# A change to a kernel

A Trainium2 kernel in raw Bass. Each change is traced through the code before it is run; then its result is given, and at the end why.

## The kernel

This version passes the check below.

~~~python
import concourse.bass as bass
from concourse import mybir
from contextlib import ExitStack
def metaformer_kernel(nc, x, ln0_g, ln0_b, ln1_g, ln1_b, ln2_g, ln2_b,
                      W_out, W_whiten, W_key, W_recep, W_value,
                      W_ffn, V_ffn, bn_gamma, bn_beta, out):
    f32, f32r, i32 = mybir.dt.float32, mybir.dt.float32r, mybir.dt.int32
    ALU, ACT, AX = mybir.AluOpType, mybir.ActivationFunctionType, mybir.AxisListType
    B, C, H, Wd = x.shape
    T = H * Wd
    N = 512
    NT = B * T // N
    TPB = T // N
    HB = W_key.shape[0] // C
    L = 32
    CPT = N // L
    NC = T // L
    BLK = N // C
    WARM = 14
    TOL = 2.0 ** -21
    G = 2
    GC = NC // G
    GT = TPB // G
    LN_EPS = 1e-5
    KAPPA = (1.0 + LN_EPS) ** -0.5
    EPS0 = LN_EPS * 1e-6 / (1.0 + LN_EPS)
    x_d = x.rearrange("b c h w -> b c (h w)")
    out_d = out.rearrange("b c h w -> b c (h w)")
    xp_d = nc.dram_tensor("x_prime", (C, NT * N), f32, kind="Internal").ap()
    wx_d = nc.dram_tensor("w_x", (C, NT * N), f32, kind="Internal").ap()
    ctx = ExitStack()
    with ctx:
        def sb(name, cols, dt=f32, rows=C):
            return ctx.enter_context(nc.sbuf_tensor(name, [rows, cols], dt))
        def sem(name):
            return ctx.enter_context(nc.semaphore(name))
        def sems(name, n):
            return [sem(f"{name}{i}") for i in range(n)]
        ident = sb("ident", C)
        center = sb("center", C)
        neg_half = sb("neg_half", BLK)
        vecs = sb("vecs", 8)
        g1, b1, g2, b2, gamma, beta = (vecs[:, k:k + 1] for k in range(2, 8))
        ln0_rows = sb("ln0_rows", 2 * N)
        g0_row, b0_row = ln0_rows[:, 0:N], ln0_rows[:, N:2 * N]
        hid_bias = sb("hid_bias", HB + 1)
        key_hi, key_lo = sb("key_hi", HB * C, f32r), sb("key_lo", HB * C, f32r)
        rec_hi, rec_lo = sb("rec_hi", C, f32r), sb("rec_lo", C, f32r)
        wf_T = sb("wf_T", C)
        value_T = sb("value_T", HB * C)
        small_T = sb("small_T", 4 * C)
        out_T, rec_T, ffn_T, V_T = (small_T[:, k * C:(k + 1) * C] for k in range(4))
        y2_hi, y2_lo = sb("y2_hi", N, f32r), sb("y2_lo", N, f32r)
        wx_even = sb("wx_even", T)
        arena = sb("arena", 44 * N)
        wx_buf = [wx_even[:, :], arena[:, 0:T]]
        arena_at = [0]
        def tile(n=1):
            at = arena_at[0]
            arena_at[0] += n
            return [arena[:, (at + k) * N:(at + k + 1) * N] for k in range(n)]
        x_in = tile(8)
        (xn,), (xg,), (u,) = (tile() for _ in range(3))
        t0, t1 = tile(2), tile(2)
        (sg,), (y1,), (gate,), (y2,) = (tile() for _ in range(4))
        xt = tile(4)
        relu = tile(HB)
        hid = tile(HB)
        recep = tile(2)
        (rkv,) = tile()
        xp = tile(2)
        (wn,) = tile()
        wx = tile(2)
        assert arena_at[0] <= 44
        stage = arena[:, T:T + 3 * 4 * N]
        LNS = ("0", "1", "2", "e")
        st = {k: sb(f"st{k}", BLK * 6) for k in LNS}
        mv = {k: sb(f"mv{k}", BLK * 2) for k in LNS}
        veps = {k: sb(f"veps{k}", BLK) for k in LNS}
        rs = {k: sb(f"rs{k}", BLK) for k in LNS}
        shift0 = sb("shift0", BLK)
        bn_parts = sb("bn_parts", NT * 6)
        bn_mv = sb("bn_mv", 2)
        bn_small = sb("bn_small", 3)
        bn_scale = sb("bn_scale", 1)
        bn_bias = sb("bn_bias", 1)
        warm_y = sb("warm_y", NC)
        start_y = sb("start_y", NC)
        pre = sb("pre", NC)
        diff = pre
        agree = sb("agree", B)
        agree_all = sb("agree_all", 1)
        agree_f = sb("agree_f", 1, rows=1)
        agree_i = sb("agree_i", 1, i32, rows=1)
        banks = [ctx.enter_context(nc.psum_tensor(f"bank{k}", [C, N], f32)) for k in range(8)]
        p_x, p_u, p_xp, p_wx, p_ha, p_hb, p_y2, p_kv = banks
        p_hid = (p_hb, p_ha, p_y2, p_hb)
        weights_in, pool_prep, dve_prep, pe_prep = (sem(n) for n in ("weights_in", "pool_prep", "dve_prep", "pe_prep"))
        x_loaded = sems("x_loaded", 8)
        xp_stored = sems("xp_stored", 2)
        wx_stored = sems("wx_stored", 2)
        var_ok = {k: sem(f"var{k}_ok") for k in LNS}
        mv_part = {k: sem(f"mv{k}_part") for k in LNS}
        aggr_turn = sem("aggr_turn")
        shift0_ok, u_ok, y2_ok, wn_ok, y2_lo_ok, rkv_ok, t1_ok, xt_ok, bn_ok = (
            sem(n) for n in ("shift0_ok", "u_ok", "y2_ok", "wn_ok", "y2_lo_ok", "rkv_ok", "t1_ok", "xt_ok", "bn_ok"))
        rs_ok = {k: sem(f"rs{k}_ok") for k in LNS}
        xg_ok, t0_ok, gate_ok, xp_ok = (sem(n) for n in ("xg_ok", "t0_ok", "gate_ok", "xp_ok"))
        hid_ok, sg_ok, y1_ok, xn_ok, y2_hi_ok, recep_ok, relu_ok, wx_ok = (
            sem(n) for n in ("hid_ok", "sg_ok", "y1_ok", "xn_ok", "y2_hi_ok", "recep_ok", "relu_ok", "wx_ok"))
        x_tr, t1_tr, xp_tr, u_tr, y2_tr, wn_tr = (
            sem(n) for n in ("x_tr", "t1_tr", "xp_tr", "u_tr", "y2_tr", "wn_tr"))
        att_mm, rec_mm, hid_mm, kva_mm, kv_mm, wx_mm = (
            sem(n) for n in ("att_mm", "rec_mm", "hid_mm", "kva_mm", "kv_mm", "wx_mm"))
        bn_dve, bn_pool, bn_ready = sem("bn_dve"), sem("bn_pool"), sem("bn_ready")
        wx_back = sems("wx_back", 2)
        stage_in = sems("stage_in", 3)
        stage_out = sems("stage_out", 3)
        z_mm, pre_ok, y_ok = sems("z_mm", G), sems("pre_ok", G), sems("y_ok", G)
        start_ok, added, checked, checked_part, flag_mm, flag_part, flag_ok = (
            sem(n) for n in ("start_ok", "added", "checked", "checked_part", "flag_mm", "flag_part", "flag_ok"))
        seq_in, seq_out, seq_free, seq_z, seq_pre, seq_y, seq_add, seq_zero = (
            sem(n) for n in ("seq_in", "seq_out", "seq_free", "seq_z", "seq_pre", "seq_y", "seq_add", "seq_zero"))
        PREP_DMAS = 8 + 2 * BLK + 7
        LAG = 7
        FIRST = LAG + 3
        LOOP_END = (NT - FIRST) // 8 * 8
        def phase1(eng, step):
            for i in range(FIRST):
                step(0, i)
            with eng.Fori(0, LOOP_END - 7, 8) as base:
                for m in range(FIRST, FIRST + 8):
                    step(base, m)
            for i in range(FIRST + LOOP_END, NT + LAG):
                step(0, i)
        def live(base, n):
            return not isinstance(base, int) or 0 <= base + n < NT
        def wait(eng, s, count):
            if not isinstance(count, int) or count > 0:
                eng.wait_ge(s, count)
        def ring(base, m, size, each=16):
            return base * (each // size) + each * (m // size + 1)
        seq_wx = wx_even[:, 0:B * N].rearrange("c (b n) -> c b n", b=B)
        seq_xp = wx_even[:, B * N:2 * B * N].rearrange("c (b n) -> c b n", b=B)
        seq_y_buf = start_y[:, 0:B]
        seq_pre_buf = pre[:, 0:B]
        def blocks(ap):
            return ap.rearrange("p (j c) -> p j c", c=C)
        def by_block(buf):
            return buf[:, :].rearrange("p (j k) -> p j k", j=BLK)
        def per_token(ap):
            return ap.unsqueeze(2).to_broadcast([C, BLK, C])
        def by_step(buf):
            return buf.rearrange("p (t s c) -> p t s c", s=L, c=CPT)
        def group_of(buf, g, s):
            return by_step(buf)[:, g * GT:(g + 1) * GT, bass.ds(s, 1), :].rearrange("p t s c -> p (t s) c")
        def cols(ap):
            return ap.rearrange("p (t c) -> p t c", c=CPT)
        block = ctx.enter_context(nc.Block())
        @block.sync
        def _(sp):
            for k, v in enumerate((ln0_g, ln0_b, ln1_g, ln1_b, ln2_g, ln2_b, bn_gamma, bn_beta)):
                sp.dma_start(vecs[:, k:k + 1], v.rearrange("(c o) -> c o", o=1)).then_inc(weights_in, 16)
            for k, v in enumerate((ln0_g, ln0_b)):
                for j in range(BLK):
                    at = k * N + j * C
                    sp.dma_start(ln0_rows[:, at:at + C], v.partition_broadcast(C)).then_inc(weights_in, 16)
            sp.dma_start(hid[0][:, :].rearrange("p (j c) -> p j c", c=C),
                         W_key.rearrange("(j p) c -> p j c", p=C)).then_inc(weights_in, 16)
            sp.dma_start(hid[1][:, :], W_value).then_inc(weights_in, 16)
            for k, w in enumerate((W_out, W_recep, W_ffn, V_ffn)):
                sp.dma_start(hid[2][:, k * C:(k + 1) * C], w).then_inc(weights_in, 16)
            sp.dma_start(hid[3][:, 0:C], W_whiten).then_inc(weights_in, 16)
            def load_and_store(b, base, m):
                if live(base, m - 8):
                    wait(sp, xt_ok, base + m - 7)
                if live(base, m):
                    col = (base + m - b * TPB) * N
                    sp.dma_start(x_in[m % 8], x_d[b, :, bass.ds(col, N)]).then_inc(x_loaded[m % 8], 16)
                if live(base, m - 10):
                    wait(sp, xp_ok, base + m - 9)
                    sp.dma_start(xp_d[:, bass.ds((base + m - 10) * N, N)], xp[m % 2]).then_inc(xp_stored[m % 2], 16)
                if live(base, m - 12):
                    wait(sp, wx_ok, base + m - 11)
                    sp.dma_start(wx_d[:, bass.ds((base + m - 12) * N, N)], wx[m % 2])\
                      .then_inc(wx_stored[m % 2], 16)
            for m in range(16):
                load_and_store(0, 0, m)
            for b in range(B):
                if b == 2:
                    for s in wx_stored:
                        sp.wait_ge(s, 16 * TPB // 2)
                    sp.dma_start(wx_buf[0], wx_d[:, 0:T]).then_inc(wx_back[0], 16)
                with sp.Fori(max(b * TPB, 16), (b + 1) * TPB - 7, 8) as base:
                    for m in range(8):
                        load_and_store(b, base, m)
            for m in range(NT, NT + 12):
                load_and_store(B - 1, 0, m)
            for s in xp_stored + wx_stored:
                sp.wait_ge(s, 16 * NT // 2)
            sp.wait_ge(bn_ok, NT)
            sp.dma_start(wx_buf[1], wx_d[:, T:2 * T]).then_inc(wx_back[1], 16)
            SW = 4 * N
            NS = NT // 4
            def stage_load(k):
                if k >= 3:
                    sp.wait_ge(stage_out[k % 3], 16 * (k // 3))
                sp.dma_start(stage[:, (k % 3) * SW:(k % 3 + 1) * SW], xp_d[:, k * SW:(k + 1) * SW])\
                  .then_inc(stage_in[k % 3], 16)
            stage_load(0)
            stage_load(1)
            for k in range(NS):
                if k + 2 < NS:
                    stage_load(k + 2)
                sp.wait_ge(added, 4 * (k + 1))
                b, col = k // (TPB // 4), k % (TPB // 4) * SW
                sp.dma_start(out_d[b, :, col:col + SW], stage[:, (k % 3) * SW:(k % 3 + 1) * SW])\
                  .then_inc(stage_out[k % 3], 16)
                if (k + 1) % (TPB // 4) == 0 and b + 2 < B:
                    sp.wait_ge(checked, b + 1)
                    sp.dma_start(wx_buf[b % 2], wx_d[:, (b + 2) * T:(b + 3) * T]).then_inc(wx_back[b % 2], 16)
            for s in range(3):
                sp.wait_ge(stage_out[s], 16 * ((NS - 1 - s) // 3 + 1))
            sp.wait_ge(flag_ok, 1)
            ok = sp.alloc_register("sp_ok")
            sp.reg_load(ok, agree_i[0:1, 0:1])
            with sp.If_eq(ok, 0):
                with sp.Fori(0, TPB) as t:
                    for dst, src in ((seq_wx, wx_d), (seq_xp, xp_d)):
                        sp.dma_start(dst, src.rearrange("c (b n) -> c b n", b=B)[:, :, bass.ds(t * N, N)])\
                          .then_inc(seq_in, 16)
                    sp.wait_ge(seq_add, (t + 1) * N)
                    sp.dma_start(out_d.rearrange("b c n -> c b n")[:, :, bass.ds(t * N, N)], seq_xp)\
                      .then_inc(seq_out, 16)
                    sp.wait_ge(seq_out, (t + 1) * 16)
                    sp.sem_inc(seq_free, 1)
            with sp.Else():
                sp.nop()
        @block.tensor
        def _(pe):
            pe.wait_ge(weights_in, 16 * PREP_DMAS)
            pe.wait_ge(pool_prep, 3)
            for j in range(HB):
                pe.transpose(p_x[:, j * C:(j + 1) * C], hid[0][:, j * C:(j + 1) * C], ident[:, :])
                pe.transpose(p_y2[:, j * C:(j + 1) * C], hid[1][:, j * C:(j + 1) * C], ident[:, :])
                mm = pe.transpose(p_xp[:, j * C:(j + 1) * C], hid[2][:, j * C:(j + 1) * C], ident[:, :])
            mm.then_inc(pe_prep, 1)
            pe.wait_ge(dve_prep, 5)
            pe.matmul(p_u[:, 0:C], center[:, :], ffn_T, start=True, stop=True)
            pe.matmul(p_ha[:, :], hid[3][:, 0:C], sg, start=True, stop=True)
            pe.matmul(p_hb[:, 0:C], hid[3][:, 0:C], rec_T, start=True, stop=True).then_inc(pe_prep, 1)
            pe.wait_ge(dve_prep, 10)
            for j in range(HB):
                pe.matmul(p_kv[:, j:j + 1], y1[:, j * C:(j + 1) * C], b2, start=True, stop=True)
            pe.matmul(p_kv[:, HB:HB + 1], gate[:, 0:C], b2, start=True, stop=True)
            pe.matmul(p_x[:, :], center[:, :], y2, start=True, stop=True)
            pe.matmul(p_y2[:, 0:C], center[:, :], u[:, 0:C], start=True, stop=True).then_inc(pe_prep, 1)
            pe.wait_ge(dve_prep, 15)
            def turn(bank, tile):
                for j in range(BLK):
                    mm = pe.transpose(bank[:, j * C:(j + 1) * C], tile[:, j * C:(j + 1) * C], ident[:, :])
                return mm
            def mm3(bank, hi, lo, m_hi, m_lo):
                pe.matmul(bank, lo, m_hi, start=True, stop=False)
                pe.matmul(bank, hi, m_lo, start=False, stop=False)
                return pe.matmul(bank, hi, m_hi, start=False, stop=True)
            def mm_tokens(bank, tile, weights):
                for j in range(BLK):
                    mm = pe.matmul(bank[:, j * C:(j + 1) * C], tile[:, j * C:(j + 1) * C], weights,
                                   start=True, stop=True)
                return mm
            def step(base, m):
                n0, n1, n2, n3, n4, n5, n6 = (m - k for k in range(7))
                def hidden(j):
                    mm3(p_hid[j][:, :], key_hi[:, j * C:(j + 1) * C], key_lo[:, j * C:(j + 1) * C],
                        y2_hi[:, :], y2_lo[:, :]).then_inc(hid_mm, 1)
                def value(second):
                    for j in range(2 * second, 2 * second + 2):
                        wait(pe, hid_ok, 4 * (base + n4) + j + 1)
                        mm = pe.matmul(p_kv[:, :], value_T[:, j * C:(j + 1) * C], hid[j],
                                       start=(j == 0), stop=(j == HB - 1))
                    mm.then_inc(kv_mm if second else kva_mm, 1)
                if live(base, n0):
                    wait(pe, x_loaded[n0 % 8], ring(base, n0, 8))
                    wait(pe, xn_ok, base + n0)
                    turn(p_x, x_in[n0 % 8]).then_inc(x_tr, 1)
                if live(base, n3):
                    wait(pe, y2_ok, base + n3 + 1)
                    wait(pe, relu_ok, 4 * (base + n3) - 1)
                    turn(p_y2, y2).then_inc(y2_tr, 1)
                if live(base, n2):
                    wait(pe, gate_ok, base + n2 + 1)
                    if not live(base, n1):
                        wait(pe, t1_ok, base + n2)
                    mm_tokens(p_u, gate, out_T).then_inc(att_mm, 1)
                if live(base, n4):
                    wait(pe, rkv_ok, base + n4)
                    value(0)
                if live(base, n5):
                    wait(pe, xp_ok, base + n5 + 1)
                    if live(base, n5 - 2):
                        wait(pe, wx_ok, base + n5 - 1)
                    else:
                        wait(pe, mv_part["e"], 2 * (base + n5) - 1)
                    turn(p_xp, xp[n5 % 2]).then_inc(xp_tr, 1)
                if live(base, n4):
                    value(1)
                if live(base, n3):
                    wait(pe, y2_hi_ok, base + n3 + 1)
                    wait(pe, y2_lo_ok, base + n3 + 1)
                    mm3(p_ha[:, :], rec_hi[:, :], rec_lo[:, :], y2_hi[:, :], y2_lo[:, :]).then_inc(rec_mm, 1)
                    wait(pe, relu_ok, 4 * (base + n3))
                    hidden(0)
                if live(base, n1):
                    wait(pe, u_ok, base + n1 + 1)
                    wait(pe, t1_ok, base + n1)
                    turn(p_u, u).then_inc(u_tr, 1)
                if live(base, n2):
                    wait(pe, t1_ok, base + n2 + 1)
                    if live(base, n6):
                        wait(pe, wn_ok, base + n6 + 1)
                    else:
                        wait(pe, xt_ok, base + n2)
                    turn(p_wx, t1[n2 % 2]).then_inc(t1_tr, 1)
                if live(base, n3):
                    wait(pe, recep_ok, base + n3 + 1)
                    hidden(1)
                    hidden(2)
                if live(base, n6):
                    wait(pe, wn_ok, base + n6 + 1)
                    if live(base, n5):
                        wait(pe, mv_part["e"], 2 * (base + n5) + 1)
                    else:
                        wait(pe, wx_ok, base + n6)
                    turn(p_xp, wn).then_inc(wn_tr, 1)
                if live(base, n3):
                    wait(pe, relu_ok, 4 * (base + n3) + 1)
                    hidden(3)
                if live(base, n5):
                    if live(base, n2):
                        wait(pe, xt_ok, base + n2 + 1)
                    mm_tokens(p_wx, xp[n5 % 2], wf_T[:, :]).then_inc(wx_mm, 1)
            phase1(pe, step)
            def v_y(g, y):
                pe.matmul(banks[g][:, 0:GC], V_T, y, start=True, stop=True).then_inc(z_mm[g], 1)
            pe.wait_ge(bn_ok, NT)
            for b in range(B):
                done = b * (WARM + L)
                with pe.Fori(1, WARM) as w:
                    for g in range(G):
                        pe.wait_ge(y_ok[g], w + done)
                        v_y(g, warm_y[:, g * GC:(g + 1) * GC])
                pe.wait_ge(start_ok, 2 * b + 2)
                for g in range(G):
                    v_y(g, start_y[:, g * GC:(g + 1) * GC])
                with pe.Fori(1, L) as s:
                    for g in range(G):
                        pe.wait_ge(y_ok[g], s + done + WARM)
                        v_y(g, group_of(wx_buf[b % 2], g, s - 1))
            pe.wait_ge(checked, B + 1)
            pe.transpose(banks[2][0:1, 0:C], agree_all[:, :], ident[:, :]).then_inc(flag_mm, 1)
            pe.wait_ge(flag_ok, 1)
            ok = pe.alloc_register("pe_ok")
            pe.reg_load(ok, agree_i[0:1, 0:1])
            with pe.If_eq(ok, 0):
                pe.wait_ge(seq_zero, 1)
                pe.matmul(banks[3][:, 0:B], V_T, seq_y_buf, start=True, stop=True).then_inc(seq_z, 1)
                with pe.Fori(1, T) as k:
                    pe.wait_ge(seq_y, k)
                    pe.matmul(banks[3][:, 0:B], V_T, seq_y_buf, start=True, stop=True).then_inc(seq_z, 1)
            with pe.Else():
                pe.nop()
        @block.vector
        def _(dve):
            dve.wait_ge(pool_prep, 3)
            dve.wait_ge(weights_in, 16 * PREP_DMAS)
            dve.tensor_scalar(center[:, :], ident[:, :], -1.0 / C, None, ALU.add).then_inc(dve_prep, 1)
            dve.tensor_scalar(g0_row, g0_row, KAPPA, None, ALU.mult).then_inc(dve_prep, 1)
            dve.wait_ge(pe_prep, 1)
            dve.tensor_copy(sg, p_x[:, :]).then_inc(dve_prep, 1)
            dve.tensor_scalar(value_T[:, :], p_y2[:, :], 2.0, None, ALU.mult).then_inc(dve_prep, 1)
            dve.tensor_copy(small_T[:, :], p_xp[:, :]).then_inc(dve_prep, 1)
            dve.wait_ge(pe_prep, 2)
            dve.tensor_copy(wf_T[:, :], p_u[:, 0:C]).then_inc(dve_prep, 1)
            dve.tensor_copy(y1, p_ha[:, :]).then_inc(dve_prep, 1)
            dve.tensor_copy(gate[:, 0:C], p_hb[:, 0:C]).then_inc(dve_prep, 1)
            dve.tensor_scalar(y2, p_ha[:, :], g2, None, ALU.mult).then_inc(dve_prep, 1)
            dve.tensor_scalar(u[:, 0:C], p_hb[:, 0:C], g2, None, ALU.mult).then_inc(dve_prep, 1)
            dve.wait_ge(pe_prep, 3)
            dve.tensor_copy(hid_bias[:, :], p_kv[:, 0:HB + 1]).then_inc(dve_prep, 1)
            dve.tensor_copy(key_hi[:, :], p_x[:, :]).then_inc(dve_prep, 1)
            dve.tensor_copy(rec_hi[:, :], p_y2[:, 0:C]).then_inc(dve_prep, 1)
            dve.wait_ge(dve_prep, 13)
            dve.tensor_tensor(key_lo[:, :], p_x[:, :], key_hi[:, :].bitcast(f32), ALU.subtract).then_inc(dve_prep, 1)
            dve.tensor_tensor(rec_lo[:, :], p_y2[:, 0:C], rec_hi[:, :].bitcast(f32), ALU.subtract).then_inc(dve_prep, 1)
            def sums(k, tile, base, n):
                wait(dve, mv_part[k], 2 * (base + n))
                for j in range(BLK):
                    s_ = dve.bn_stats(st[k][:, 6 * j:6 * j + 6], tile[:, j * C:(j + 1) * C])
                s_.then_inc(mv_part[k], 1)
            def mean_var(k, base, n):
                wait(dve, mv_part[k], 2 * (base + n) + 1)
                wait(dve, var_ok[k], base + n)
                dve.sem_inc(aggr_turn, 1)
                for j in range(BLK):
                    s_ = dve.bn_aggr(mv[k][:, 2 * j:2 * j + 2], st[k][:, 6 * j:6 * j + 6])
                s_.then_inc(mv_part[k], 1)
            def add_eps(k, eps, base, n):
                wait(dve, mv_part[k], 2 * (base + n) + 2)
                wait(dve, rs_ok[k], base + n)
                dve.tensor_scalar(veps[k][:, :], by_block(mv[k])[:, :, 1], eps, None, ALU.add).then_inc(var_ok[k], 1)
            def scale_tokens(dst, k, src):
                return dve.tensor_tensor(blocks(dst), blocks(src), per_token(rs[k][:, :]), ALU.mult)
            def step(base, m):
                n0, n1, n2, n3, n4, n5, n6, n7 = (m - k for k in range(8))
                if live(base, n0):
                    wait(dve, x_tr, base + n0 + 1)
                    sums("0", p_x, base, n0)
                    wait(dve, shift0_ok, base + n0)
                    mean_var("0", base, n0)
                    add_eps("0", EPS0, base, n0)
                if live(base, n2):
                    wait(dve, att_mm, base + n2 + 1)
                    wait(dve, t1_tr, base + n2 - 1)
                    wait(dve, y2_ok, base + n2 - 1)
                    dve.tensor_tensor(t1[n2 % 2], p_u[:, :], t0[n2 % 2], ALU.add).then_inc(t1_ok, 1)
                if live(base, n6):
                    wait(dve, rs_ok["e"], base + n6 + 1)
                    wait(dve, wx_mm, base + n6 + 1)
                    wait(dve, wn_tr, base + n6)
                    scale_tokens(wn, "e", p_wx[:, :]).then_inc(wn_ok, 1)
                if live(base, n0):
                    wait(dve, rs_ok["0"], base + n0 + 1)
                    wait(dve, xn_ok, base + n0)
                    dve.scalar_tensor_tensor(out=shift0[:, :], in0=by_block(mv["0"])[:, :, 0], scalar=-1.0,
                                             in1=rs["0"][:, :], op0=ALU.mult, op1=ALU.mult).then_inc(shift0_ok, 1)
                if live(base, n2):
                    wait(dve, t1_ok, base + n2 + 1)
                    sums("2", t1[n2 % 2], base, n2)
                if live(base, n3):
                    wait(dve, y2_hi_ok, base + n3 + 1)
                    wait(dve, hid_mm, 4 * (base + n3))
                    dve.tensor_tensor(y2_lo[:, :], p_y2[:, :], y2_hi[:, :].bitcast(f32), ALU.subtract)\
                       .then_inc(y2_lo_ok, 1)
                if live(base, n2):
                    mean_var("2", base, n2)
                if live(base, n1):
                    wait(dve, rs_ok["1"], base + n1 + 1)
                    wait(dve, u_tr, base + n1)
                    for j in range(BLK):
                        s_ = dve.tensor_scalar(u[:, j * C:(j + 1) * C], t0[n1 % 2][:, j * C:(j + 1) * C],
                                               mv["1"][:, 2 * j:2 * j + 1], rs["1"][:, j:j + 1],
                                               ALU.subtract, ALU.mult)
                    s_.then_inc(u_ok, 1)
                if live(base, n5):
                    wait(dve, xp_tr, base + n5 + 1)
                    sums("e", p_xp, base, n5)
                if live(base, n4):
                    wait(dve, kv_mm, base + n4 + 1)
                    wait(dve, recep_ok, base + n4 + 1)
                    wait(dve, xp_ok, base + n4)
                    dve.tensor_tensor(rkv, p_kv[:, :], recep[n4 % 2], ALU.mult).then_inc(rkv_ok, 1)
                if live(base, n2):
                    add_eps("2", LN_EPS, base, n2)
                if live(base, n5):
                    mean_var("e", base, n5)
                if live(base, n2):
                    wait(dve, t1_tr, base + n2 + 1)
                    wait(dve, xp_ok, base + n2 - 3)
                    dve.scalar_tensor_tensor(out=xt[n2 % 4], in0=p_wx[:, :], scalar=2.0, in1=x_in[n2 % 8],
                                             op0=ALU.mult, op1=ALU.add).then_inc(xt_ok, 1)
                if live(base, n0):
                    wait(dve, t0_ok, base + n0 + 1)
                    sums("1", t0[n0 % 2], base, n0)
                if live(base, n7):
                    wait(dve, wx_ok, base + n7 + 1)
                    dve.bn_stats(bn_parts[:, bass.ds((base + n7) * 6, 6)], wx[n7 % 2]).then_inc(bn_ok, 1)
                if live(base, n5):
                    add_eps("e", LN_EPS, base, n5)
                if live(base, n2):
                    wait(dve, rs_ok["2"], base + n2 + 1)
                    wait(dve, y2_tr, base + n2)
                    scale_tokens(y2, "2", t1[n2 % 2]).then_inc(y2_ok, 1)
                if live(base, n0):
                    wait(dve, u_ok, base + n0)
                    mean_var("1", base, n0)
                    add_eps("1", LN_EPS, base, n0)
            phase1(dve, step)
            dve.wait_ge(bn_ok, NT)
            dve.bn_aggr(bn_mv[:, :], bn_parts[:, :]).then_inc(bn_dve, 1)
            dve.wait_ge(bn_dve, 1)
            dve.tensor_scalar(bn_small[:, 0:1], bn_mv[:, 1:2], LN_EPS, None, ALU.add).then_inc(bn_dve, 1)
            dve.wait_ge(bn_pool, 1)
            dve.tensor_tensor(bn_scale[:, :], gamma, bn_small[:, 1:2], ALU.mult).then_inc(bn_dve, 1)
            dve.wait_ge(bn_dve, 3)
            dve.tensor_tensor(bn_small[:, 2:3], bn_mv[:, 0:1], bn_scale[:, :], ALU.mult).then_inc(bn_dve, 1)
            dve.wait_ge(bn_dve, 4)
            dve.tensor_tensor(bn_bias[:, :], beta, bn_small[:, 2:3], ALU.subtract).then_inc(bn_ready, 1)
            for b in range(B):
                buf = wx_buf[b % 2]
                done = b * (WARM - 1 + L)
                y_done = b * (WARM + L)
                def argument(g, s, count):
                    dve.wait_ge(z_mm[g], count)
                    dve.scalar_tensor_tensor(out=cols(pre[:, g * GC:(g + 1) * GC]), in0=group_of(buf, g, s),
                                             scalar=bn_scale[:, 0:1], in1=cols(banks[g][:, 0:GC]),
                                             op0=ALU.mult, op1=ALU.add).then_inc(pre_ok[g], 1)
                dve.wait_ge(bn_ready, 1)
                dve.wait_ge(wx_back[b % 2], 16 * (b // 2 + 1))
                with dve.Fori(1, WARM) as w:
                    for g in range(G):
                        argument(g, w + (L - WARM), w + done)
                for g in range(G):
                    dve.wait_ge(y_ok[g], y_done + WARM)
                dve.tensor_copy(start_y[:, 1:NC], warm_y[:, 0:NC - 1]).then_inc(start_ok, 1)
                dve.memset(start_y[:, 0:1], 0.0).then_inc(start_ok, 1)
                for g in range(G):
                    argument(g, 0, done + WARM)
                with dve.Fori(1, L) as s:
                    for g in range(G):
                        argument(g, s, s + done + WARM)
                for g in range(G):
                    dve.wait_ge(y_ok[g], y_done + WARM + L)
                dve.tensor_tensor(cols(diff[:, :]), by_step(buf)[:, :, L - 1, :], cols(warm_y[:, :]), ALU.subtract)\
                   .then_inc(checked_part, 1)
                dve.wait_ge(checked_part, 4 * b + 1)
                dve.tensor_tensor(diff[:, :], diff[:, :], diff[:, :], ALU.mult).then_inc(checked_part, 1)
                dve.wait_ge(checked_part, 4 * b + 2)
                dve.tensor_scalar(diff[:, :], diff[:, :], TOL * TOL, None, ALU.is_le).then_inc(checked_part, 1)
                dve.wait_ge(checked_part, 4 * b + 3)
                dve.tensor_reduce(agree[:, b:b + 1], diff[:, :], AX.X, ALU.min).then_inc(checked, 1)
                dve.wait_ge(checked, b + 1)
                dve.nop().then_inc(checked_part, 1)
            dve.tensor_reduce(agree_all[:, :], agree[:, :], AX.X, ALU.min).then_inc(checked, 1)
            dve.wait_ge(flag_mm, 1)
            dve.tensor_reduce(agree_f[:, :], banks[2][0:1, 0:C], AX.X, ALU.min).then_inc(flag_part, 1)
            dve.wait_ge(flag_part, 1)
            dve.tensor_copy(agree_i[:, :], agree_f[:, :]).then_inc(flag_ok, 1)
            dve.wait_ge(flag_ok, 1)
            ok = dve.alloc_register("dve_ok")
            dve.reg_load(ok, agree_i[0:1, 0:1])
            with dve.If_eq(ok, 0):
                dve.memset(seq_y_buf, 0.0).then_inc(seq_zero, 1)
                with dve.Fori(0, TPB) as t:
                    with dve.Fori(0, CPT) as c:
                        with dve.Fori(0, L) as s:
                            k = t * N + c * L + s
                            dve.wait_ge(seq_in, (t + 1) * 32)
                            dve.wait_ge(seq_z, k + 1)
                            dve.scalar_tensor_tensor(out=seq_pre_buf, in0=seq_wx[:, :, bass.ds(s * CPT + c, 1)]
                                                     .rearrange("p b o -> p (b o)"),
                                                     scalar=bn_scale[:, 0:1], in1=banks[3][:, 0:B],
                                                     op0=ALU.mult, op1=ALU.add).then_inc(seq_pre, 1)
                            dve.wait_ge(seq_y, k + 1)
                            at = seq_xp[:, :, bass.ds(c * L + s, 1)].rearrange("p b o -> p (b o)")
                            dve.tensor_tensor(at, at, seq_y_buf, ALU.add).then_inc(seq_add, 1)
            with dve.Else():
                dve.nop()
        @block.scalar
        def _(act):
            act.wait_ge(dve_prep, 15)
            def step(base, m):
                n0, n1, _, n3, _, _, n6 = (m - k for k in range(7))
                def relus(blocks_):
                    for j in blocks_:
                        wait(act, hid_mm, 4 * (base + n3) + j + 1)
                        wait(act, hid_ok, 4 * (base + n3) - 3 + j)
                        act.activation(relu[j], p_hid[j][:, :], ACT.Relu,
                                       bias=hid_bias[:, j:j + 1]).then_inc(relu_ok, 1)
                def squares(blocks_):
                    for j in blocks_:
                        wait(act, relu_ok, 4 * (base + n3) + j + 1)
                        wait(act, kva_mm if j < 2 else kv_mm, base + n3)
                        act.activation(hid[j], relu[j], ACT.Square).then_inc(hid_ok, 1)
                if live(base, n3):
                    wait(act, y2_tr, base + n3 + 1)
                    wait(act, hid_mm, 4 * (base + n3))
                    act.activation(y2_hi[:, :], p_y2[:, :], ACT.Copy).then_inc(y2_hi_ok, 1)
                if live(base, n0):
                    wait(act, shift0_ok, base + n0 + 1)
                    wait(act, xg_ok, base + n0)
                    for j in range(BLK):
                        s_ = act.activation(xn[:, j * C:(j + 1) * C], p_x[:, j * C:(j + 1) * C], ACT.Identity,
                                            bias=shift0[:, j:j + 1], scale=rs["0"][:, j:j + 1])
                    s_.then_inc(xn_ok, 1)
                if live(base, n3):
                    wait(act, rec_mm, base + n3 + 1)
                    wait(act, rkv_ok, base + n3 - 1)
                    act.activation(recep[n3 % 2], p_ha[:, :], ACT.Sigmoid, bias=hid_bias[:, HB:HB + 1])\
                       .then_inc(recep_ok, 1)
                    relus((0,))
                if live(base, n1):
                    wait(act, u_tr, base + n1 + 1)
                    wait(act, gate_ok, base + n1)
                    act.activation(sg, p_u[:, :], ACT.Sigmoid, bias=b1, scale=g1).then_inc(sg_ok, 1)
                    act.activation(y1, p_u[:, :], ACT.Identity, bias=b1, scale=g1).then_inc(y1_ok, 1)
                if live(base, n3):
                    relus((1, 2))
                if live(base, n6):
                    wait(act, wn_tr, base + n6 + 1)
                    wait(act, wx_stored[n6 % 2], ring(base, n6 - 2, 2))
                    wait(act, bn_ok, base + n6 - 1)
                    act.activation(wx[n6 % 2].rearrange("p (s c) -> p c s", c=CPT),
                                   p_xp[:, :].rearrange("p (c s) -> p c s", s=L), ACT.Copy).then_inc(wx_ok, 1)
                if live(base, n3):
                    squares((0, 1, 2))
                    relus((3,))
                    squares((3,))
            phase1(act, step)
            act.wait_ge(bn_ready, 1)
            for b in range(B):
                buf = wx_buf[b % 2]
                done = b * (WARM - 1 + L)
                def state(g, dst, count):
                    act.wait_ge(pre_ok[g], count)
                    act.activation(dst, cols(pre[:, g * GC:(g + 1) * GC]), ACT.Sigmoid, bias=bn_bias[:, 0:1])\
                       .then_inc(y_ok[g], 1)
                act.wait_ge(wx_back[b % 2], 16 * (b // 2 + 1))
                if b:
                    act.wait_ge(checked, b)
                for g in range(G):
                    act.activation(cols(warm_y[:, g * GC:(g + 1) * GC]), group_of(buf, g, L - WARM), ACT.Sigmoid,
                                   bias=bn_bias[:, 0:1], scale=bn_scale[:, 0:1]).then_inc(y_ok[g], 1)
                with act.Fori(1, WARM) as w:
                    for g in range(G):
                        state(g, cols(warm_y[:, g * GC:(g + 1) * GC]), w + done)
                for g in range(G):
                    state(g, group_of(buf, g, 0), done + WARM)
                with act.Fori(1, L) as s:
                    for g in range(G):
                        state(g, group_of(buf, g, s), s + done + WARM)
            act.wait_ge(flag_ok, 1)
            ok = act.alloc_register("act_ok")
            act.reg_load(ok, agree_i[0:1, 0:1])
            with act.If_eq(ok, 0):
                with act.Fori(0, T) as k:
                    act.wait_ge(seq_pre, k + 1)
                    act.activation(seq_y_buf, seq_pre_buf, ACT.Sigmoid, bias=bn_bias[:, 0:1]).then_inc(seq_y, 1)
            with act.Else():
                act.nop()
        @block.gpsimd
        def _(pool):
            pool.memset(ident[:, :], 0.0).then_inc(pool_prep, 1)
            pool.memset(neg_half[:, :], -0.5).then_inc(pool_prep, 1)
            pool.wait_ge(pool_prep, 2)
            pool.affine_select(out=ident[:, :], in_=ident[:, :], compare_op=ALU.not_equal, fill=1.0,
                               base=0, pattern=[[-1, C]], channel_multiplier=1).then_inc(pool_prep, 1)
            pool.wait_ge(dve_prep, 15)
            def inv_root(k, readers, base, n):
                wait(pool, var_ok[k], base + n + 1)
                for s_ in readers:
                    wait(pool, s_, base + n)
                pool.tensor_tensor(rs[k][:, :], veps[k][:, :], neg_half[:, :], ALU.pow).then_inc(rs_ok[k], 1)
            def step(base, m):
                n0, n1, n2, _, n4, n5 = (m - k for k in range(6))
                if live(base, n0):
                    inv_root("0", (xn_ok,), base, n0)
                if live(base, n1):
                    inv_root("1", (u_ok,), base, n1)
                if live(base, n0):
                    wait(pool, xn_ok, base + n0 + 1)
                    wait(pool, t0_ok, base + n0)
                    pool.tensor_tensor(xg, xn, g0_row, ALU.mult).then_inc(xg_ok, 1)
                    wait(pool, xg_ok, base + n0 + 1)
                    wait(pool, t1_ok, base + n0 - 1)
                    wait(pool, u_ok, base + n0 - 1)
                    pool.tensor_tensor(t0[n0 % 2], xg, b0_row, ALU.add).then_inc(t0_ok, 1)
                if live(base, n4):
                    wait(pool, rkv_ok, base + n4 + 1)
                    wait(pool, xt_ok, base + n4 + 1)
                    wait(pool, xp_stored[n4 % 2], ring(base, n4 - 2, 2))
                    wait(pool, wx_mm, base + n4 - 1)
                    pool.tensor_tensor(xp[n4 % 2], rkv, xt[n4 % 4], ALU.add).then_inc(xp_ok, 1)
                if live(base, n2):
                    inv_root("2", (y2_ok,), base, n2)
                if live(base, n1):
                    wait(pool, sg_ok, base + n1 + 1)
                    wait(pool, y1_ok, base + n1 + 1)
                    wait(pool, att_mm, base + n1)
                    pool.tensor_tensor(gate, y1, sg, ALU.mult).then_inc(gate_ok, 1)
                if live(base, n5):
                    inv_root("e", (wn_ok,), base, n5)
            phase1(pool, step)
            pool.wait_ge(bn_dve, 2)
            pool.tensor_tensor(bn_small[:, 1:2], bn_small[:, 0:1], neg_half[:, 0:1], ALU.pow).then_inc(bn_pool, 1)
            for b in range(B):
                for g in range(G):
                    pool.wait_ge(y_ok[g], (b + 1) * (WARM + L))
                for t in range(TPB):
                    k = (b * TPB + t) // 4
                    if t % 4 == 0:
                        pool.wait_ge(stage_in[k % 3], 16 * (k // 3 + 1))
                    at = stage[:, ((k % 3) * 4 + t % 4) * N:((k % 3) * 4 + t % 4 + 1) * N]\
                        .rearrange("p (c s) -> p c s", s=L)
                    pool.tensor_tensor(at, at, wx_buf[b % 2][:, t * N:(t + 1) * N]
                                       .rearrange("p (s c) -> p c s", c=CPT), ALU.add).then_inc(added, 1)
_INS = ['x', 'L0_conv_ln0_g', 'L0_conv_ln0_b', 'L0_conv_ln1_g', 'L0_conv_ln1_b', 'L0_conv_ln2_g',
        'L0_conv_ln2_b', 'L0_conv_W_out', 'L0_conv_W_whiten', 'L0_conv_W_key', 'L0_conv_W_recep',
        'L0_conv_W_value', 'L0_ffn_W', 'L0_ffn_V', 'L0_ffn_gamma', 'L0_ffn_beta']
def kernel(**inputs):
    import numpy as np
    import concourse.bacc as bacc
    from concourse.bass_utils import run_bass_kernel_spmd
    nc = bacc.Bacc("TRN2", target_bir_lowering=False, num_devices=1)
    arrays, args = {}, []
    for name in _INS:
        a = np.ascontiguousarray(inputs[name])
        arrays[f"in_{name}"] = a
        args.append(nc.dram_tensor(f"in_{name}", a.shape, mybir.dt.from_np(a.dtype), kind="ExternalInput").ap())
    out = nc.dram_tensor("out", arrays["in_x"].shape, mybir.dt.float32, kind="ExternalOutput")
    metaformer_kernel(nc, *args, out.ap())
    r = run_bass_kernel_spmd(nc, [arrays], core_ids=[0])
    return r.results[0]["out"]
~~~

## The check

Each version is built for the chip and then run in the instruction-level simulator with its race detector on. The run must end, and the outputs must be finite and agree with the reference within bounds. A version can fail by a data race, a semaphore race, a deadlock, NaN or inf, wrong values, a read of memory that it has not written, or a refusal by the build. The simulator fills memory that was never written with NaN and refuses most reads of bytes that still belong to an earlier tile.

## Change 1, to the kernel above

~~~diff
--- before.py
+++ after.py
@@ -12,13 +12,13 @@
     NT = B * T // N
     TPB = T // N
     HB = W_key.shape[0] // C
-    L = 32
+    L = 16
     CPT = N // L
     NC = T // L
     BLK = N // C
     WARM = 14
     TOL = 2.0 ** -21
-    G = 2
+    G = 4
     GC = NC // G
     GT = TPB // G
     LN_EPS = 1e-5
@@ -73,6 +73,7 @@
         wx = tile(2)
         assert arena_at[0] <= 44
         stage = arena[:, T:T + 3 * 4 * N]
+        last_xp, last_y = wx_buf[(B - 2) % 2], wx_buf[(B - 1) % 2]
         LNS = ("0", "1", "2", "e")
         st = {k: sb(f"st{k}", BLK * 6) for k in LNS}
         mv = {k: sb(f"mv{k}", BLK * 2) for k in LNS}
@@ -84,10 +85,10 @@
         bn_small = sb("bn_small", 3)
         bn_scale = sb("bn_scale", 1)
         bn_bias = sb("bn_bias", 1)
-        warm_y = sb("warm_y", NC)
+        warm_y = [sb(f"warm_y{k}", NC) for k in range(2)]
         start_y = sb("start_y", NC)
         pre = sb("pre", NC)
-        diff = pre
+        diff = sb("diff", NC)
         agree = sb("agree", B)
         agree_all = sb("agree_all", 1)
         agree_f = sb("agree_f", 1, rows=1)
@@ -117,10 +118,15 @@
         stage_in = sems("stage_in", 3)
         stage_out = sems("stage_out", 3)
         z_mm, pre_ok, y_ok = sems("z_mm", G), sems("pre_ok", G), sems("y_ok", G)
-        start_ok, added, checked, checked_part, flag_mm, flag_part, flag_ok = (
-            sem(n) for n in ("start_ok", "added", "checked", "checked_part", "flag_mm", "flag_part", "flag_ok"))
+        start_ok, added, checked, checked_part, agreed, flag_mm, flag_part, flag_ok = (
+            sem(n) for n in ("start_ok", "added", "checked", "checked_part", "agreed", "flag_mm", "flag_part", "flag_ok"))
+        last_xp_in, last_dve, last_pool, last_out = (
+            sem(n) for n in ("last_xp_in", "last_dve", "last_pool", "last_out"))
         seq_in, seq_out, seq_free, seq_z, seq_pre, seq_y, seq_add, seq_zero = (
             sem(n) for n in ("seq_in", "seq_out", "seq_free", "seq_z", "seq_pre", "seq_y", "seq_add", "seq_zero"))
+        STAGE = 4
+        STAGES = TPB // STAGE
+        DVE_TILES = STAGE - 1
         PREP_DMAS = 8 + 2 * BLK + 7
         LAG = 7
         FIRST = LAG + 3
@@ -154,6 +160,12 @@
             return buf.rearrange("p (t s c) -> p t s c", s=L, c=CPT)
         def group_of(buf, g, s):
             return by_step(buf)[:, g * GT:(g + 1) * GT, bass.ds(s, 1), :].rearrange("p t s c -> p (t s) c")
+        def wx_in(b):
+            return 16 if b < 2 else 16 + 16 * STAGES * (b // 2)
+        def add_last(eng, t, done):
+            at = last_xp[:, t * N:(t + 1) * N].rearrange("p (c s) -> p c s", s=L)
+            eng.tensor_tensor(at, at, last_y[:, t * N:(t + 1) * N].rearrange("p (s c) -> p c s", c=CPT), ALU.add)\
+               .then_inc(done, 1)
         def cols(ap):
             return ap.rearrange("p (t c) -> p t c", c=CPT)
         block = ctx.enter_context(nc.Block())
@@ -200,8 +212,8 @@
                 sp.wait_ge(s, 16 * NT // 2)
             sp.wait_ge(bn_ok, NT)
             sp.dma_start(wx_buf[1], wx_d[:, T:2 * T]).then_inc(wx_back[1], 16)
-            SW = 4 * N
-            NS = NT // 4
+            SW = STAGE * N
+            NS = (B - 1) * STAGES
             def stage_load(k):
                 if k >= 3:
                     sp.wait_ge(stage_out[k % 3], 16 * (k // 3))
@@ -210,17 +222,25 @@
             stage_load(0)
             stage_load(1)
             for k in range(NS):
+                b, at = k // STAGES, k % STAGES * SW
                 if k + 2 < NS:
                     stage_load(k + 2)
-                sp.wait_ge(added, 4 * (k + 1))
-                b, col = k // (TPB // 4), k % (TPB // 4) * SW
-                sp.dma_start(out_d[b, :, col:col + SW], stage[:, (k % 3) * SW:(k % 3 + 1) * SW])\
+                sp.wait_ge(added, STAGE * (k + 1))
+                sp.dma_start(out_d[b, :, at:at + SW], stage[:, (k % 3) * SW:(k % 3 + 1) * SW])\
                   .then_inc(stage_out[k % 3], 16)
-                if (k + 1) % (TPB // 4) == 0 and b + 2 < B:
-                    sp.wait_ge(checked, b + 1)
-                    sp.dma_start(wx_buf[b % 2], wx_d[:, (b + 2) * T:(b + 3) * T]).then_inc(wx_back[b % 2], 16)
+                free = wx_buf[b % 2][:, at:at + SW]
+                if b + 2 < B:
+                    sp.dma_start(free, wx_d[:, (b + 2) * T + at:(b + 2) * T + at + SW]).then_inc(wx_back[b % 2], 16)
+                elif b + 2 == B:
+                    sp.dma_start(free, xp_d[:, (B - 1) * T + at:(B - 1) * T + at + SW]).then_inc(last_xp_in, 16)
+            for k in range(STAGES):
+                sp.wait_ge(last_dve, DVE_TILES * (k + 1))
+                sp.wait_ge(last_pool, (STAGE - DVE_TILES) * (k + 1))
+                sp.dma_start(out_d[B - 1, :, k * SW:(k + 1) * SW], last_xp[:, k * SW:(k + 1) * SW])\
+                  .then_inc(last_out, 16)
             for s in range(3):
                 sp.wait_ge(stage_out[s], 16 * ((NS - 1 - s) // 3 + 1))
+            sp.wait_ge(last_out, 16 * STAGES)
             sp.wait_ge(flag_ok, 1)
             ok = sp.alloc_register("sp_ok")
             sp.reg_load(ok, agree_i[0:1, 0:1])
@@ -349,7 +369,7 @@
                 with pe.Fori(1, WARM) as w:
                     for g in range(G):
                         pe.wait_ge(y_ok[g], w + done)
-                        v_y(g, warm_y[:, g * GC:(g + 1) * GC])
+                        v_y(g, warm_y[b % 2][:, g * GC:(g + 1) * GC])
                 pe.wait_ge(start_ok, 2 * b + 2)
                 for g in range(G):
                     v_y(g, start_y[:, g * GC:(g + 1) * GC])
@@ -357,7 +377,7 @@
                     for g in range(G):
                         pe.wait_ge(y_ok[g], s + done + WARM)
                         v_y(g, group_of(wx_buf[b % 2], g, s - 1))
-            pe.wait_ge(checked, B + 1)
+            pe.wait_ge(agreed, B + 1)
             pe.transpose(banks[2][0:1, 0:C], agree_all[:, :], ident[:, :]).then_inc(flag_mm, 1)
             pe.wait_ge(flag_ok, 1)
             ok = pe.alloc_register("pe_ok")
@@ -496,6 +516,9 @@
             dve.tensor_tensor(bn_small[:, 2:3], bn_mv[:, 0:1], bn_scale[:, :], ALU.mult).then_inc(bn_dve, 1)
             dve.wait_ge(bn_dve, 4)
             dve.tensor_tensor(bn_bias[:, :], beta, bn_small[:, 2:3], ALU.subtract).then_inc(bn_ready, 1)
+            def all_agree(b):
+                dve.wait_ge(checked, b + 1)
+                dve.tensor_reduce(agree[:, b:b + 1], diff[:, :], AX.X, ALU.min).then_inc(agreed, 1)
             for b in range(B):
                 buf = wx_buf[b % 2]
                 done = b * (WARM - 1 + L)
@@ -506,32 +529,30 @@
                                              scalar=bn_scale[:, 0:1], in1=cols(banks[g][:, 0:GC]),
                                              op0=ALU.mult, op1=ALU.add).then_inc(pre_ok[g], 1)
                 dve.wait_ge(bn_ready, 1)
-                dve.wait_ge(wx_back[b % 2], 16 * (b // 2 + 1))
+                dve.wait_ge(wx_back[b % 2], wx_in(b))
                 with dve.Fori(1, WARM) as w:
                     for g in range(G):
                         argument(g, w + (L - WARM), w + done)
                 for g in range(G):
                     dve.wait_ge(y_ok[g], y_done + WARM)
-                dve.tensor_copy(start_y[:, 1:NC], warm_y[:, 0:NC - 1]).then_inc(start_ok, 1)
+                dve.tensor_copy(start_y[:, 1:NC], warm_y[b % 2][:, 0:NC - 1]).then_inc(start_ok, 1)
                 dve.memset(start_y[:, 0:1], 0.0).then_inc(start_ok, 1)
                 for g in range(G):
                     argument(g, 0, done + WARM)
                 with dve.Fori(1, L) as s:
                     for g in range(G):
                         argument(g, s, s + done + WARM)
-                for g in range(G):
-                    dve.wait_ge(y_ok[g], y_done + WARM + L)
-                dve.tensor_tensor(cols(diff[:, :]), by_step(buf)[:, :, L - 1, :], cols(warm_y[:, :]), ALU.subtract)\
-                   .then_inc(checked_part, 1)
-                dve.wait_ge(checked_part, 4 * b + 1)
-                dve.tensor_tensor(diff[:, :], diff[:, :], diff[:, :], ALU.mult).then_inc(checked_part, 1)
-                dve.wait_ge(checked_part, 4 * b + 2)
-                dve.tensor_scalar(diff[:, :], diff[:, :], TOL * TOL, None, ALU.is_le).then_inc(checked_part, 1)
-                dve.wait_ge(checked_part, 4 * b + 3)
-                dve.tensor_reduce(agree[:, b:b + 1], diff[:, :], AX.X, ALU.min).then_inc(checked, 1)
-                dve.wait_ge(checked, b + 1)
-                dve.nop().then_inc(checked_part, 1)
-            dve.tensor_reduce(agree_all[:, :], agree[:, :], AX.X, ALU.min).then_inc(checked, 1)
+                if b:
+                    all_agree(b - 1)
+            for g in range(G):
+                dve.wait_ge(y_ok[g], B * (WARM + L))
+            for k in range(STAGES):
+                dve.wait_ge(last_xp_in, 16 * (k + 1))
+                for t in range(DVE_TILES):
+                    add_last(dve, k * STAGE + t, last_dve)
+            all_agree(B - 1)
+            dve.wait_ge(agreed, B)
+            dve.tensor_reduce(agree_all[:, :], agree[:, :], AX.X, ALU.min).then_inc(agreed, 1)
             dve.wait_ge(flag_mm, 1)
             dve.tensor_reduce(agree_f[:, :], banks[2][0:1, 0:C], AX.X, ALU.min).then_inc(flag_part, 1)
             dve.wait_ge(flag_part, 1)
@@ -615,15 +636,15 @@
                     act.wait_ge(pre_ok[g], count)
                     act.activation(dst, cols(pre[:, g * GC:(g + 1) * GC]), ACT.Sigmoid, bias=bn_bias[:, 0:1])\
                        .then_inc(y_ok[g], 1)
-                act.wait_ge(wx_back[b % 2], 16 * (b // 2 + 1))
-                if b:
-                    act.wait_ge(checked, b)
+                act.wait_ge(wx_back[b % 2], wx_in(b))
+                if b > 1:
+                    act.wait_ge(checked, b - 1)
                 for g in range(G):
-                    act.activation(cols(warm_y[:, g * GC:(g + 1) * GC]), group_of(buf, g, L - WARM), ACT.Sigmoid,
+                    act.activation(cols(warm_y[b % 2][:, g * GC:(g + 1) * GC]), group_of(buf, g, L - WARM), ACT.Sigmoid,
                                    bias=bn_bias[:, 0:1], scale=bn_scale[:, 0:1]).then_inc(y_ok[g], 1)
                 with act.Fori(1, WARM) as w:
                     for g in range(G):
-                        state(g, cols(warm_y[:, g * GC:(g + 1) * GC]), w + done)
+                        state(g, cols(warm_y[b % 2][:, g * GC:(g + 1) * GC]), w + done)
                 for g in range(G):
                     state(g, group_of(buf, g, 0), done + WARM)
                 with act.Fori(1, L) as s:
@@ -683,17 +704,33 @@
             phase1(pool, step)
             pool.wait_ge(bn_dve, 2)
             pool.tensor_tensor(bn_small[:, 1:2], bn_small[:, 0:1], neg_half[:, 0:1], ALU.pow).then_inc(bn_pool, 1)
+            def check(b):
+                if b:
+                    pool.wait_ge(agreed, b)
+                pool.tensor_tensor(cols(diff[:, :]), by_step(wx_buf[b % 2])[:, :, L - 1, :], cols(warm_y[b % 2][:, :]),
+                                   ALU.subtract).then_inc(checked_part, 1)
+                pool.wait_ge(checked_part, 2 * b + 1)
+                pool.tensor_tensor(diff[:, :], diff[:, :], diff[:, :], ALU.mult).then_inc(checked_part, 1)
+                pool.wait_ge(checked_part, 2 * b + 2)
+                pool.tensor_scalar(diff[:, :], diff[:, :], TOL * TOL, None, ALU.is_le).then_inc(checked, 1)
             for b in range(B):
                 for g in range(G):
                     pool.wait_ge(y_ok[g], (b + 1) * (WARM + L))
-                for t in range(TPB):
-                    k = (b * TPB + t) // 4
-                    if t % 4 == 0:
-                        pool.wait_ge(stage_in[k % 3], 16 * (k // 3 + 1))
-                    at = stage[:, ((k % 3) * 4 + t % 4) * N:((k % 3) * 4 + t % 4 + 1) * N]\
-                        .rearrange("p (c s) -> p c s", s=L)
-                    pool.tensor_tensor(at, at, wx_buf[b % 2][:, t * N:(t + 1) * N]
-                                       .rearrange("p (s c) -> p c s", c=CPT), ALU.add).then_inc(added, 1)
+                if b < B - 1:
+                    check(b)
+                    for t in range(TPB):
+                        k = (b * TPB + t) // STAGE
+                        if t % STAGE == 0:
+                            pool.wait_ge(stage_in[k % 3], 16 * (k // 3 + 1))
+                        at = (k % 3 * STAGE + t % STAGE) * N
+                        xp_ = stage[:, at:at + N].rearrange("p (c s) -> p c s", s=L)
+                        pool.tensor_tensor(xp_, xp_, wx_buf[b % 2][:, t * N:(t + 1) * N]
+                                           .rearrange("p (s c) -> p c s", c=CPT), ALU.add).then_inc(added, 1)
+            for k in range(STAGES):
+                pool.wait_ge(last_xp_in, 16 * (k + 1))
+                for t in range(DVE_TILES, STAGE):
+                    add_last(pool, k * STAGE + t, last_pool)
+            check(B - 1)
 _INS = ['x', 'L0_conv_ln0_g', 'L0_conv_ln0_b', 'L0_conv_ln1_g', 'L0_conv_ln1_b', 'L0_conv_ln2_g',
         'L0_conv_ln2_b', 'L0_conv_W_out', 'L0_conv_W_whiten', 'L0_conv_W_key', 'L0_conv_W_recep',
         'L0_conv_W_value', 'L0_ffn_W', 'L0_ffn_V', 'L0_ffn_gamma', 'L0_ffn_beta']
~~~

### Trace

1. The diff, hunk by hunk.
   - `L` 32 to 16 and `G` 2 to 4: chunk geometry, and the PSUM banks of the scan.
   - `last_xp`, `last_y`: names for the two `wx_buf` halves.
   - `warm_y` becomes two buffers and `diff` gets its own.
   - New semaphores `agreed`, `last_xp_in`, `last_dve`, `last_pool`, `last_out`; constants `STAGE`, `STAGES`, `DVE_TILES`.
   - Helpers `wx_in`, `add_last`.
   - sync: `wx_buf` reloads are cut into stages, the last image's x' goes into `last_xp`, and the last image's stores change.
   - tensor: `warm_y[b % 2]`, and a wait on `agreed`.
   - vector: the check leaves; `all_agree` and three of every four last adds arrive.
   - scalar: `wx_in(b)`, and the `checked` wait is one image later.
   - gpsimd: `check(b)`, and one of every four last adds.

2. Geometry. The shape of x is not printed. `stage` ends at `T + 12 * N`, inside 44N, so T is at most 32N. With T = 32N = 16384: TPB = 32, CPT = 32, NC = 1024, GC = 256, GT = 8. `group_of` gives 8 × 32 = 256 columns, equal to GC. A matmul writes 256 fp32, or 1 KiB, inside one 2 KiB bank. Warm steps run w = 1..13 and read step `w + (L - WARM)` = 3..15; the initial read is step 2. All lie below 16.

3. Space. Five NC buffers of 4 KiB replace three of 2 KiB, 14 KiB more. The arena (88 KiB), `wx_even` (64 KiB), constants (about 19 KiB) and five NC buffers (20 KiB) come to about 191 KiB, plus small buffers and `bn_parts` at 24 bytes per tile. That is well below the roughly 208 KiB usable.

4. Do groups 2 and 3 collide with phase 1 in banks 2 and 3, which are `p_xp` and `p_wx`? Tensor waits `pe.wait_ge(bn_ok, NT)`. The last `bn_ok` follows `wx_ok`, so scalar has read `p_xp`; that followed `wn_tr` and `wn_ok`, so vector has read `p_wx`. The statistics read of `p_xp` precedes `rs_ok["e"]`, which precedes `wn_ok`. At the end, the transpose into `banks[2]` waits `agreed` = B + 1, which follows `checked` = B, the last `y_ok` and `pre_ok`. The bank-3 fallback waits `flag_ok`. No overlap.

5. Scan counts. Each image gives y_ok[g] 1 + 13 + 1 + 15 = 30 = WARM + L, and z_mm[g] 13 + 1 + 15 = 29. Image 0 ends at 30 and 29, image 1 at 60 and 59. The `done` values in tensor, scalar and vector use exactly these, so each wait finds its increment.

6. Is `warm_y` overwritten while still read? Scalar at b = 2 rewrites buffer 0 after `checked` ≥ 1. In `check(0)` the subtract increments `checked_part`; the square waits 1; the comparison waits 2 and increments `checked`. The buffer-0 read is complete by then. Vector's copy into `start_y` precedes `start_ok`, then the matmul on it, then later states. Images 0 and 1 use different buffers. Closed.

7. Is `diff` safe, and can its two owners lock up? `check(1)` waits `agreed` ≥ 1, raised by `all_agree(0)` after vector's image-1 scan, which does not need Pool's image-1 check. At the end Pool waits B - 1, already raised during image B - 1; vector then waits `checked` = B. No cycle. The three Pool operations on `diff` keep partitions aligned, are all in SBUF, and are joined by semaphore waits.

8. Can a staged reload overwrite live `wx_buf` data? At k = 0 sync waits `added` ≥ 4 before loading columns 0..4N. Those adds follow `check(b)`, whose last instruction waited for the read of the L - 1 column to finish. Pool also waited for all four final `y_ok`, which follow every tensor and vector read of the image. Columns match: stage k%8 covers tiles 4(k%8)..+3.

9. `wx_back` has eight reload DMAs possibly in flight on one semaphore. For b = 2, `wx_in` is 16 + 128 = 144, the sum of every increment issued so far. Any later reload of the same buffer can start only after image 2's adds, which follow this wait. Only the complete set can reach 144. Closed.

10. `last_xp_in` has the same issue shape but different waits. Sync in image B - 2 runs, per stage, `elif b + 2 == B:` and a DMA with `.then_inc(last_xp_in, 16)`. Eight DMAs write eight column ranges. Vector and Pool run `wait_ge(last_xp_in, 16 * (k + 1))` for 16, 32, …, 128, and use stage k's columns after each. Does anything finish load k before load k+1 starts?
    - Between two loads sync waits `added` ≥ 4(k+2), a Pool count for the stage buffers. Pool's adds there depend on `stage_in`, not on `last_xp_in`.
    - `stage_load(k + 2)` waits `stage_out`, a store's completion, again not this load.
    - No instruction in sync's loop waits `last_xp_in`.
    So loads 0 and 1 can both be in flight. The Trainium skill's DMA page states that up to 16 engines each post +1, that completion is not FIFO per issuing engine, and that two in-flight DMAs sharing one semaphore let a wait pass before the earlier one has landed. Example: 12 increments from load 0 and 4 from load 1 make 16, and `add_last` for tiles 0..2 reads columns that four engines have not written.

11. Could all loads be ordered before the consumers' first wait by another path? Vector first waits y_ok[g] = B·30. Image B - 1's scan starts from `wx_back[(B - 1) % 2]`, the other buffer, and does not depend on `last_xp_in`. Pool waits the same `y_ok` after its image B - 2 adds. That gives time, since a scan of 30 steps is long beside a few DMAs, but no edge. At the middle trip k = 3 vector's wait for 64 can likewise be met by increments of load 4; k = 7, at 128, is exact. The wait of 16 remains one that different increments can meet.

12. The base code's per-tile DMA waits differ. `x_loaded` has eight semaphores by m % 8, `stage_in` three by k % 3, and `xp_stored` two with Pool waiting `xp_stored` before refilling; each has one DMA outstanding. `weights_in` is waited at its full total, and `seq_in` on each trip at `(t + 1) * 32`, the sum of every load issued so far, with the next loads behind `seq_add`. Nothing there supplies the missing order.

13. Remaining places. `last_dve` reaches 3(k+1) and `last_pool` k+1, matching sync's waits; each has one in-order engine as source. `last_out` is waited at its total, 16·STAGES. The fallback loads wait behind `last_out` and `flag_ok`. Arithmetic of the adds and of the chunk permutation is consistent at L = 16, since both phase 1's write and `add_last` use `L` and `CPT`.

14. Weighing. Deadlock, banks, space and values closed. One fault remains: the intermediate thresholds on `last_xp_in`, with several DMAs sharing it and no order between one load's increments and the next one's. In an ordinary run the data will very likely have landed, so values would be right; a detector that follows ordering rather than timing would report the semaphore before any output is compared. Doubt remains over whether the simulator treats loads of one queue as ordered. The forecast is a semaphore race at the first `last_xp_in` wait.

Verdict before the run: it fails with a semaphore race (chance of passing: 30 in 100).

### Result

The version failed with a semaphore race.

~~~text
SemaphoreRace: DVE (I-6288) waits for semaphore $193 last_xp_in >= 16, which can be met by SP (I-979) (incremented it to 16) and also by SP (I-979) (incremented it to 16), SP (I-984) (incremented it to 32), SP (I-989) (incremented it to 48), SP (I-994) (incremented it to 64), SP (I-999) (incremented it to 80), SP (I-1010) (incremented it to 128): on hardware the wait may pass after either.
~~~

## Trying a fix

Step 10 found it: the vector wait on `last_xp_in >= 16` can be met by I-979 alone or by a mix with later loads up to 128. The repair needs a count that only complete loads reach: the total, `16 * STAGES`. Pool's wait has the same slip.

~~~diff
--- before.py
+++ after.py
@@ -548,5 +548,5 @@
                 dve.wait_ge(y_ok[g], B * (WARM + L))
             for k in range(STAGES):
-                dve.wait_ge(last_xp_in, 16 * (k + 1))
+                dve.wait_ge(last_xp_in, 16 * STAGES)
                 for t in range(DVE_TILES):
                     add_last(dve, k * STAGE + t, last_dve)
@@ -728,5 +728,5 @@
                                            .rearrange("p (s c) -> p c s", c=CPT), ALU.add).then_inc(added, 1)
             for k in range(STAGES):
-                pool.wait_ge(last_xp_in, 16 * (k + 1))
+                pool.wait_ge(last_xp_in, 16 * STAGES)
                 for t in range(DVE_TILES, STAGE):
                     add_last(pool, k * STAGE + t, last_pool)
~~~

The `STAGES` loads of `last_xp` add `16 * STAGES` in all, so no partial set can meet either wait. Sync issues them after `added` counts from images up to B - 2, which need none of the last adds, so the later wait closes no cycle. No semaphore or buffer is added. `wx_back` and `last_out` are already waited at totals. The remaining risk is a fault hidden behind this first message, in the moved check or the reloads. Chance of passing: 88 in 100.

The patched version passed the check.

The run confirms that waiting for the total at both places removes the race that the checker named, and the check finds no second fault behind it; the patched version was not run on a chip. The patch cures the fault. With it, the first last-image adds may no longer start before the later x' loads have landed, which loads on separate semaphores would still allow. The Pool hunk was not run alone, so its need is not proven, though the same code shape is there. The code shows no other place to mend.

## Why change 1 failed

The deciding rule is on the Trainium skill's DMA page: engines post +1 independently, so with two DMAs in flight on one semaphore a wait can pass before the earlier one has landed. Before the change, the last image's x' came through `stage`, where the three `stage_in` semaphores each had one load outstanding. A chip could be harmed: the skill reports stale partitions from this pattern on trn2. Here the scan before the wait makes a read before the data has landed unlikely (inferred, not run).

The trace in hindsight. The forecast before the change's run was right. Steps 10 and 11 decided it and hold; the patched version uses the one exact count that step 11 names. Step 5 has a false count: image 1 ends with `z_mm` at 58, which is 2 × 29, not 59; the printed waits also reach 58, so its conclusion holds. Step 2 assumed T = 32N; the message's 128 gives eight stages of four tiles and confirms it. The result also settles the doubt in step 14 for loads 0 and 1: the checker does not treat these two loads of one queue as ordered in completion.

To carry over. When a change cuts one load into stages that share a semaphore, check for each intermediate wait that every load it does not count is ordered after that wait, or after the completion of the loads it counts; otherwise wait for the total, or give each in-flight load its own semaphore.
